# A change to a kernel

A Trainium2 kernel in Tile for eight cores. Each change is traced through the code before it is run; then its result is given, and at the end why.

## The inputs

From the reference program:

~~~python
kernel_name = 'mk_decoder_postln_d1_seqx_r4_727fcc'
~~~

The reference program's inputs, by name, type and shape, before any split over the cores:

~~~text
x: bfloat16 [8, 256, 256]
ctx_1024: bfloat16 [8, 256, 256]
L0_attn_Wqkv: bfloat16 [768, 256]
L0_attn_bqkv: bfloat16 [768]
L0_attn_Wo: bfloat16 [256, 256]
L0_attn_bo: bfloat16 [256]
L0_xattn_Wq: bfloat16 [256, 256]
L0_xattn_bq: bfloat16 [256]
L0_xattn_Wk: bfloat16 [256, 256]
L0_xattn_bk: bfloat16 [256]
L0_xattn_Wv: bfloat16 [256, 256]
L0_xattn_bv: bfloat16 [256]
L0_xattn_gamma: bfloat16 [256]
L0_xattn_beta: bfloat16 [256]
L0_ffn_w_router: bfloat16 [256, 8]
L0_ffn_wi: bfloat16 [8, 256, 1024]
L0_ffn_wo: bfloat16 [8, 1024, 256]
~~~

## The kernel

This version passes the check below. Parts that the changes do not touch are left out, as marked.

~~~python
import numpy as np
import concourse.bass as bass
from concourse import mybir
from concourse.kernels.custom_comms.operand import get_peer_info
from concourse.libnrt import ArmIdentity
BF = mybir.dt.bfloat16
F32 = mybir.dt.float32
I32 = mybir.dt.int32
U32 = mybir.dt.uint32
AF = mybir.ActivationFunctionType
ALU = mybir.AluOpType
AX = mybir.AxisListType
ALL8 = [list(range(8))]
CORES = ("core_a", "core_b", "hbm")
def input_shard_spec():
    return {
        "x": (CORES, None, None),
        "ctx_1024": (CORES, None, None),
        "L0_ffn_wi": (CORES, None, None),
        "L0_ffn_wo": (CORES, None, None),
    }
def kernel(tc, ins, outs):
# ... lines 23 to 29 left out
    ):
        def T(shape, dt, name):
            return sb.tile(shape, dt, name=name)
        def PS(shape, dt=F32):
            return pst.tile(shape, dt, name="ps", tag="ps")
        def bank(s, shape):
            return psc.tile(shape, F32, name="sc", tag="sc%d" % s)
        def mm(o, l, r, start, stop):
            nc.tensor.matmul(o, lhsT=l, rhs=r, start=start, stop=stop)
        def rows(ap):
            return ap.rearrange("(a p) f -> p a f", p=128)
        def load(eng, shape, name, src):
            t = T(shape, BF, name)
            eng.dma_start(out=t[:], in_=src)
            return t
# ... lines 45 to 55 left out
        c_n = load(nc.sync, [128, 2, 256], "c_n", rows(ins["ctx_1024"][0]))
        wx = {}
# ... lines 58 to 65 left out
        bx = {k: brow[:, i, :] for i, k in enumerate(("sv", "k", "v", "o", "q"))}
        bqcol = load(nc.sync, [128, 2], "bqcol", ins["L0_xattn_bq"].rearrange("(a p) -> p a", p=128))
# ... lines 68 to 74 left out
        NEG = -1.0e30
        def sel(o, i, pattern, op, base, cm, fill=0.0):
            nc.gpsimd.affine_select(out=o, in_=i, pattern=pattern, compare_op=op, fill=fill, base=base, channel_multiplier=cm)
# ... lines 78 to 81 left out
        ident = T([128, 128], BF, "ident")
# ... lines 83 to 92 left out
        mkE = T([128, 1], F32, "mkE")
        nc.vector.tensor_single_scalar(out=mkE[:], in_=pb[:], scalar=0.0, op=ALU.is_equal)
        mkO = T([128, 1], F32, "mkO")
        nc.vector.tensor_single_scalar(out=mkO[:], in_=pb[:], scalar=16.0, op=ALU.is_equal)
        ncau = T([128, 128], BF, "ncau")
# ... lines 98 to 103 left out
        mbnd = T([128, 64], BF, "mbnd")
# ... lines 105 to 107 left out
        va = T([128, 3, 16, 17], BF, "va")
        nc.gpsimd.memset(va[:, :, :, 16:17], 1.0)
        cva = T([128, 2, 16, 17], BF, "cva")
# ... lines 111 to 128 left out
        nc.gpsimd.memset(scg[:, 16:17], 0.0)
        def evac(eng, o, i):
            if eng == "v":
                nc.vector.tensor_copy(out=o, in_=i)
            else:
                nc.scalar.copy(out=o, in_=i)
        def transp(dst, srcs, eng="v"):
            p = PS([128, len(srcs), 128], BF)
            for i, s in enumerate(srcs):
                nc.tensor.transpose(p[:, i, :], s, ident[:])
            evac(eng, dst, p[:])
        def blocks(t):
            return [t[:, a, b * 128:(b + 1) * 128] for b in range(2) for a in range(2)]
        def sq(t):
            return t[:].rearrange("p b (a t) -> p b a t", a=2)
        def proj_N(W, src, t0, bias=None):
            p = PS([128, 256])
            mm(p[:], src[:, 0, t0:t0 + 128], W[:, 0, :], True, False)
            mm(p[:], src[:, 1, t0:t0 + 128], W[:, 1, :], False, bias is None)
            if bias is not None:
                mm(p[:], onesb[:, 0:128], bias, False, True)
            return p
        def heads(ap):
            return ap.rearrange("p (h d) -> p h d", d=16)
        def warm(n, src):
            w = PS([128, 256])
            for i in range(n):
                mm(w[:], src[:, 0:128], src[:, 0:256], True, True)
        def tp(srcs):
            p = PS([128, len(srcs), 128], BF)
            for i, s in enumerate(srcs):
                nc.tensor.transpose(p[:, i, :], s, ident[:])
            return p
        def proj_t(W, src, t, cols, bias=None):
            n = cols.stop - cols.start
            p = PS([128, n])
            o = t * 128
            mm(p[:], W[:, 0, o:o + 128], src[:, 0, cols], True, False)
            mm(p[:], W[:, 1, o:o + 128], src[:, 1, cols], False, bias is None)
            if bias is not None:
                mm(p[:], bias[:, o:o + 128], onesb[:, 0:n], False, True)
            return p
        def drain(*gens):
            for g in gens:
                for _ in g:
                    pass
        def step(g, n=1):
            for _ in range(n):
                next(g, None)
        xT = T([128, 2, 256], BF, "xT")
        wqT = T([128, 2, 256], BF, "wqT")
        wkT = T([128, 2, 256], BF, "wkT")
        wvT = T([128, 2, 256], BF, "wvT")
        woT = T([128, 2, 256], BF, "woT")
        qT = T([128, 2, 256], BF, "qT")
        kE = T([128, 2, 256], BF, "kE")
        kO = T([128, 2, 256], BF, "kO")
        ALLT = slice(0, 256)
        KW = (0, 0, 64, 128)
        VW = (0, 0, 1, 2)
        pt = T([128, 4, 4, 2, 2, 64], BF, "pt")
        pc = T([128, 3, 4, 2, 2, 128], BF, "pc")
        hsel = T([128, 16, 128], BF, "hsel")
        mS = T([128, 2, 256], BF, "mS")
        mC = T([128, 2, 256], BF, "mC")
        def minus_max(o, h, mT, c0, n, stop):
            for i in range(2):
                mm(o, hsel[:, h, :], mT[:, i, c0:c0 + n], False, stop and i == 1)
        def self_mask(a, s):
            sc = bank(s, [128, 2, 2, 2, 64])
            m = nslf[:, a, :, :].unsqueeze(2).to_broadcast([128, 2, 4, 64])
            mm(sc[:].rearrange("p q t r c -> p q (t r) c"), ident[:], m, True, False)
            return sc
        def self_scores(a, s, sc=None, safe=False):
            add = sc is not None
            if not add:
                sc = bank(s, [128, 2, 2, 2, 64])
            r = slice(32 * s, 32 * s + 32)
            for t, par, q2 in [(t, par, q2) for t in range(2) for par in range(2) for q2 in range(2)]:
                qb = a * 2 + q2
                o = sc[:, q2, t, par, :]
                last = not add or q2 + t + par == 3
                mm(o, (kE, kO)[par][r, t, KW[qb]:KW[qb] + 128], qT[r, t, qb * 64:qb * 64 + 64], not add, last and not safe)
                if safe:
                    minus_max(o, t * 8 + s * 2 + par, mS, qb * 64, 64, last)
            d = pt[:, s, a * 2:a * 2 + 2, :, :, :]
            nc.scalar.activation(out=d, in_=sc[:], func=AF.Exp, scale=0.25)
        def self_factor(s):
            d = pt[:, s, 2:4, :, :, :].rearrange("p q t r c -> p (q t r) c")
            nc.vector.tensor_tensor(out=d, in0=d, in1=mbnd[:].unsqueeze(1).to_broadcast([128, 8, 64]), op=ALU.mult)
        def cross_mask(ch, s):
            sc = bank(s, [128, 2, 2, 128])
            if ch != 1:
                mm(sc[:].rearrange("p t r c -> p (t r) c"), ident[:], ncau[:].unsqueeze(1).to_broadcast([128, 4, 128]), True, False)
            return sc
        def cross_scores(ch, s, sc, safe=False):
            kt, qt = ch // 2, (ch + 1) // 2
            r = slice(32 * s, 32 * s + 32)
            for t, par in [(t, par) for t in range(2) for par in range(2)]:
                last = ch == 1 or t + par == 2
                o = sc[:, t, par, :]
                mm(o, (ckE, ckO)[par][r, t, kt * 128:kt * 128 + 128], cqT[r, t, qt * 128:qt * 128 + 128], ch == 1, last and not safe)
                if safe:
                    minus_max(o, t * 8 + s * 2 + par, mC, qt * 128, 128, last)
            nc.scalar.activation(out=pc[:, ch, s, :, :, :], in_=sc[:], func=AF.Exp, scale=0.25)
        def stats_of(src):
            st = wk.tile([128, 6], F32, name="st")
            nc.vector.bn_stats(out=st[:], in_=src)
            mv = wk.tile([128, 2], F32, name="mv")
            nc.vector.bn_aggr(out=mv[:], in_=st[:])
            return mv
        def rstd_of(mv, pool=False, rs=None):
            if rs is None:
                rs = wk.tile([128, 1], F32, name="rs")[:]
            if pool:
                nc.gpsimd.tensor_scalar(out=rs, in0=mv[:, 1:2], scalar1=1e-5, scalar2=None, op0=ALU.add)
                nc.gpsimd.tensor_tensor(out=rs, in0=rs, in1=nhalf[:], op=ALU.pow)
                return rs
            nc.scalar.activation(out=rs, in_=mv[:, 1:2], func=AF.Ln, bias=epsb[:])
            nc.scalar.activation(out=rs, in_=rs, func=AF.Exp, scale=-0.5)
            return rs
        def normalize(dst, src, mv, rs):
            nc.vector.tensor_scalar(out=dst, in0=src, scalar1=mv[:, 0:1], scalar2=rs, op0=ALU.subtract, op1=ALU.mult)
        rzall = T([128, 4, 16], F32, "rzall")
        def weighted(dst, p, i):
            nc.vector.reciprocal(out=rzall[:, i, :], in_=p[:, :, 16])
            nc.vector.tensor_tensor(out=heads(dst), in0=p[:, :, 0:16], in1=rzall[:, i, :].unsqueeze(2).to_broadcast([128, 16, 16]), op=ALU.mult)
        def tp2(t, a):
            return tp([t[:, a, b * 128:(b + 1) * 128] for b in range(2)])
        y = T([128, 2, 256], BF, "y")
        yT = T([128, 2, 256], BF, "yT")
        x1 = T([128, 2, 256], BF, "x1")
        x1T = T([128, 2, 256], BF, "x1T")
        cqT = T([128, 2, 256], BF, "cqT")
        x1b = T([128, 2, 256], BF, "x1b")
        cq = T([128, 2, 256], BF, "cq")
        cT = T([128, 2, 256], BF, "cT")
        ckE = T([128, 2, 256], BF, "ckE")
        ckO = T([128, 2, 256], BF, "ckO")
# ... lines 268 to 271 left out
        coT = T([128, 2, 256], BF, "coT")
        uxs = T([128, 2, 8], F32, "uxs")
        rs1 = T([128, 2], F32, "rs1")
        rs2 = T([128, 2], F32, "rs2")
        lg = T([128, 2, 8], F32, "lg")
        mx = T([128, 2, 8], F32, "mx")
        ix = T([128, 2, 8], U32, "ix")
        def self_tail(a, fill=lambda n, src: None):
            tk = slice(a * 128, a * 128 + 128)
            p = PS([128, 16, 17])
            for s in range(4):
                if s == 2:
                    yield
                for q2 in range(2):
                    qb = a * 2 + q2
                    for t in range(2):
                        for par in range(2):
                            h = t * 8 + s * 2 + par
                            mm(p[64 * q2:64 * q2 + 64, h, :], pt[:, s, qb, t, par, :], va[:, VW[qb], h, :], True, True)
            yield
            weighted(y[:, a, :], p, a)
            yield
            p = tp2(y, a)
            nc.vector.tensor_copy(out=yT[:, :, tk], in_=p[:])
            yield
            p = PS([128, 256])
            mm(p[:], ident[:], x_n[:, a, :], True, False)
            mm(p[:], onesb[:, 0:128], bx["o"], False, False)
            mm(p[:], yT[:, 0, tk], woT[:, 0, :], False, False)
            mm(p[:], yT[:, 1, tk], woT[:, 1, :], False, True)
            yield
            mv = stats_of(p[:])
            rs = rstd_of(mv)
            yield
            normalize(x1[:, a, :], p[:], mv, rs)
            yield
            p = tp2(x1, a)
            nc.vector.tensor_copy(out=x1T[:, :, tk], in_=p[:])
            yield
            p0 = proj_t(wx["q"], x1T, 0, tk)
            p1 = proj_t(wx["q"], x1T, 1, tk)
            nc.scalar.activation(out=cqT[:, 0, tk], in_=p0[:], func=AF.Relu, bias=bqcol[:, 0:1])
            if a == 0:
                nc.scalar.activation(out=cqT[:, 1, tk], in_=p1[:], func=AF.Relu, bias=bqcol[:, 1:2])
            else:
                nc.vector.tensor_scalar(out=cqT[:, 1, tk], in0=p1[:], scalar1=bqcol[:, 1:2], scalar2=0.0, op0=ALU.add, op1=ALU.max)
            yield
        whl = T([128, 2, 2, 8], BF, "whl")
        ghl = T([128, 2, 2, 8], BF, "ghl")
        def split(dst, f):
            nc.gpsimd.tensor_copy(out=dst[:, 0, :, :], in_=f)
            nc.gpsimd.tensor_tensor(out=dst[:, 1, :, :], in0=f, in1=dst[:, 0, :, :], op=ALU.subtract)
        def centred(parts, name):
            p = PS([128, 2, 8])
            for b in range(2):
                for i, w in enumerate(parts):
                    mm(p[:, b, :], ident[:], w[:, b, :], i == 0, False)
                    for k in range(2):
                        mm(p[:, b, :], negm[:], w[:, k, :], False, i == len(parts) - 1 and k == 1)
            f = T([128, 2, 8], F32, name)
            nc.scalar.copy(out=f[:], in_=p[:])
            return f
        def router_weights():
            f = centred([wr[:]], "wcf")
            split(whl, f[:])
            g = T([128, 2, 8], F32, "gf")
            nc.gpsimd.tensor_tensor(out=g[:], in0=f[:], in1=gcol[:].unsqueeze(2).to_broadcast([128, 2, 8]), op=ALU.mult)
            gp = T([128, 2, 2, 8], BF, "gp")
            split(gp, g[:])
            yield
            f = centred([gp[:, 0], gp[:, 1]], "gcf")
            split(ghl, f[:])
            yield
        def cross_q(a):
            nc.gpsimd.tensor_tensor(out=x1b[:, a, :], in0=x1[:, a, :], in1=bet[:], op=ALU.add)
            tk = slice(a * 128, a * 128 + 128)
            for b in range(2):
                nc.gpsimd.tensor_scalar(out=x1bT[:, b, tk], in0=x1T[:, b, tk], scalar1=betcol[:, b:b + 1], scalar2=None, op0=ALU.add)
            p = proj_N(wx["q"], x1T, a * 128, bx["q"])
            nc.vector.tensor_scalar(out=cq[:, a, :], in0=p[:], scalar1=0.0, scalar2=None, op0=ALU.max)
        def cross_tail(a):
            p = PS([128, 16, 17])
            for s in range(4):
                if s == 2:
                    yield
                for t in range(2):
                    for par in range(2):
                        h = t * 8 + s * 2 + par
                        for ch in ((0,), (2, 1))[a]:
                            mm(p[:, h, :], pc[:, ch, s, t, par, :], cva[:, ch // 2, h, :], ch != 1, ch != 2)
            yield
            nc.vector.reciprocal(out=rzall[:, 2 + a, :], in_=p[:, :, 16])
            yield
            nc.vector.tensor_tensor(out=heads(co[:, a, :]), in0=p[:, :, 0:16], in1=rzall[:, 2 + a, :].unsqueeze(2).to_broadcast([128, 16, 16]), op=ALU.mult)
            yield
            nc.vector.tensor_tensor(out=co[:, a, :], in0=co[:, a, :], in1=cq[:, a, :], op=ALU.add)
            yield
            st = wk.tile([128, 6], F32, name="st")
            nc.vector.bn_stats(out=st[:], in_=co[:, a, :])
            yield
            mv = wk.tile([128, 2], F32, name="mv")
            nc.vector.bn_aggr(out=mv[:], in_=st[:])
            rs = rstd_of(mv, a == 0, rs1[:, a:a + 1])
            yield
            nc.vector.scalar_tensor_tensor(out=s2[:, a, :], in0=co[:, a, :], scalar=mv[:, 0:1], in1=gam[:], op0=ALU.subtract, op1=ALU.mult)
            yield
            nc.vector.scalar_tensor_tensor(out=s2[:, a, :], in0=s2[:, a, :], scalar=rs, in1=x1b[:, a, :], op0=ALU.mult, op1=ALU.add)
            yield
            st = wk.tile([128, 6], F32, name="st")
            nc.vector.bn_stats(out=st[:], in_=s2[:, a, :])
            yield
            mv = wk.tile([128, 2], F32, name="mv")
            nc.vector.bn_aggr(out=mv[:], in_=st[:])
            rs = rstd_of(mv, False, rs2[:, a:a + 1])
            yield
            if a == 0:
                nmr = wk.tile([128, 1], F32, name="nmr")
                nc.vector.tensor_scalar(out=nmr[:], in0=mv[:, 0:1], scalar1=rs, scalar2=-1.0, op0=ALU.mult, op1=ALU.mult)
                nc.scalar.activation(out=x2[:, a, :], in_=s2[:, a, :], func=AF.Identity, scale=rs, bias=nmr[:])
            else:
                normalize(x2[:, a, :], s2[:, a, :], mv, rs)
            yield
        def router(a):
            tk = slice(a * 128, a * 128 + 128)
            pu = PS([128, 8])
            for i in range(4):
                mm(pu[:], x1bT[:, i % 2, tk], whl[:, i // 2, i % 2, :], i == 0, i == 3)
            nc.scalar.copy(out=uxs[:, a, :], in_=pu[:])
            yield
            p = tp2(co, a)
            yield
            nc.vector.tensor_copy(out=coT[:, :, tk], in_=p[:])
            yield
            pu = PS([128, 8])
            for i in range(4):
                mm(pu[:], coT[:, i % 2, tk], ghl[:, i // 2, i % 2, :], i == 0, i == 3)
            yield
            nc.vector.scalar_tensor_tensor(out=lg[:, a, :], in0=pu[:], scalar=rs1[:, a:a + 1], in1=uxs[:, a, :], op0=ALU.mult, op1=ALU.add)
            yield
            nc.vector.max(out=mx[:, a, :], in_=lg[:, a, :])
            yield
            nc.vector.max_index(out=ix[:, a, :], in_max=mx[:, a, :], in_values=lg[:, a, :])
            yield
        def count_bad():
            f = rzall[:].rearrange("p i h -> p (i h)")
            cl = wk.tile([128, 64], F32, name="cl")
            nc.vector.tensor_scalar(out=cl[:], in0=f, scalar1=1e-25, scalar2=1e25, op0=ALU.max, op1=ALU.min)
            yield
            nc.vector.tensor_tensor(out=cl[:], in0=cl[:], in1=f, op=ALU.is_equal)
            yield
            bd = wk.tile([128, 1], F32, name="bd")
            nc.vector.tensor_reduce(out=bd[:], in_=cl[:], axis=AX.X, op=ALU.add)
            yield
            nc.vector.tensor_scalar(out=ix[:, 0, 7:8], in0=bd[:], scalar1=-1.0, scalar2=64.0, op0=ALU.mult, op1=ALU.add)
            yield
        x2all = T([128, 2, 8, 256], BF, "x2all")
        ixall = T([128, 8, 16], U32, "ixall")
        eid = T([128, 1], F32, "eid")
        M = T([128, 2, 2, 8], BF, "M")
        S = T([128, 32], F32, "S")
# ... lines 432 to 452 left out
        badi = T([1, 1], I32, "badi")
        bsum = T([128, 1], F32, "bsum")
        bsb = T([128, 1], BF, "bsb")
        pidg = nc.gpsimd.partition_id()
        nc.gpsimd.tensor_copy(out=eid[:], in_=iot8[:, bass.ds(pidg, 1)])
        def exchanges():
            return tc.collective(
                replica_groups=ALL8,
                shared_outs=[t[:] for t in (x2all, ixall, Pall, eoM, eoRall, oall)],
                sems=12,
            )
        def sender(cc, nsem):
            def bcast(dst, src, repeat="R p f -> S p R f", sizes=None):
                sem = next(nsem)
                inc = cc.remote_dma_broadcast_einops(dst, src, remote_sem=sem, repeat=repeat, sizes=sizes)
                cc.wait_inc(sem, inc, acquire=[dst])
            return bcast
        place = {}
        for k in range(128):
            ident_k = ArmIdentity(k, n=128)
            place[ident_k.logical] = ident_k.pa
        pieces = [(a, slice(i, i + n)) for a, i, n in ((0, 0, 32), (0, 32, 96), (1, 0, 64), (1, 64, 64))]
        def to_first(dst, src):
            sems = [next(nsem) for _ in range(4)]
            for arm in tc.SwitchCoreId([mybir.EngineType.Pool], n=128):
                r = arm.logical % 8
                base = arm.logical - r
                peer = get_peer_info(arm.pa, place[base])
                for i, (a, h) in enumerate(pieces):
                    cc.remote_dma(dst[h, a, r, :], src[h, a, :], remote_sem=sems[i], pid=peer.peer_pid, routing_id=peer.peer_routing_id, dma_engine_mask=peer.peer_dma_mask)
                if r == 0:
                    n = sum(bin(get_peer_info(place[base + q], arm.pa).peer_dma_mask).count("1") for q in range(8))
                    for i, (a, h) in enumerate(pieces):
                        cc.wait_inc(sems[i], n, acquire=[dst[h, a, :, :]])
        def moe(bcast, pid, pidt, first=False, fill=lambda n, src: None, late=iter(())):
            bcast(ixall[:], ix[:].rearrange("p a k -> p (a k)"))
# ... lines 489 to 491 left out
            Mf = M[:].rearrange("p g k j -> p (g k j)")
            nc.vector.tensor_tensor_scan(out=Sc[:], data0=scg[:], data1=Mf, initial=0.0, op0=ALU.mult, op1=ALU.add)
            p = PS([128, 32])
            mm(p[:], alow[:], Mf, True, False)
            mm(p[:], onesb[:, 0:128], Sc[:], False, True)
            fill(6, x2[:, 0, :])
            drain(late)
            bcast(x2all[:, 1, :, :], x2[:, 1, :])
            nc.vector.tensor_tensor(out=S[:], in0=p[:], in1=Mf, op=ALU.mult)
            Sv = S[:].rearrange("p (g k j) -> p g k j", g=2, k=2)
            nc.vector.tensor_tensor(out=Pf[:], in0=Sv[:, :, 0, :], in1=Sv[:, :, 1, :], op=ALU.add)
            def gates():
                nc.vector.tensor_tensor(out=lm[:], in0=lg[:], in1=mx[:, :, 0:1].to_broadcast([128, 2, 8]), op=ALU.subtract)
                yield
                for a in range(2):
                    nc.scalar.activation(out=pr_[:, a, :], in_=lm[:, a, :], func=AF.Exp, scale=rs2[:, a:a + 1], accum_out=zs[:, a:a + 1])
                yield
                nc.vector.reciprocal(out=zs[:], in_=zs[:])
                yield
                nc.vector.tensor_tensor(out=gt[:], in0=pr_[:], in1=zs[:].unsqueeze(2).to_broadcast([128, 2, 8]), op=ALU.mult)
            nc.scalar.copy(out=Pe[:], in_=Pf[:].rearrange("p g j -> p (g j)"))
            bcast(Pall[:], Pe[:])
            gate = gates()
            order = [(g, j) for a in range(2) for g in range(2) for j in range(a, 8, 2)]
            for n, (g, j) in enumerate(order):
# ... lines 517 to 519 left out
                elif n in (6, 11):
                    nc.scalar.activation(out=d, in_=iot[:], func=AF.Abs, scale=-1.0, bias=Pf[:, g, j:j + 1])
                    nc.scalar.activation(out=d, in_=d, func=AF.Relu, scale=-1.0, bias=1.0)
                else:
                    nc.vector.tensor_scalar(out=d, in0=iot[:], scalar1=Pf[:, g, j:j + 1], scalar2=None, op0=ALU.is_equal)
                if n == 7:
                    step(gate)
            drain(gate)
            nc.scalar.copy(out=Po[:, 1, :, :, :], in_=gt[:].unsqueeze(3).to_broadcast([128, 2, 8, 16]))
            p = [[PS([128, 160]) for _ in range(2)] for _ in range(2)]
            nc.gpsimd.tensor_copy(out=Po[:, 0, :, :, :], in_=Pall[:, :, bass.ds(pidg * 2, 2)].rearrange("p e a -> p a e").unsqueeze(3).to_broadcast([128, 2, 8, 16]))
            for n, (g, j) in enumerate(order):
                r, a = g * 4 + j // 2, j % 2
                for b in range(2):
                    mm(p[g][b][:], x2all[:, a, r, b * 128:b * 128 + 128], disp[:, g * 8 + j, :], j == 0, j == 7)
            p3 = [bank(a, [128, 256]) for a in range(2)]
            pp = bank(2, [128, 2, 2, 128])
            for j in range(2):
                for k in range(2):
                    mm(pp[:, j, k, :], Po[:, j, k, :, :].rearrange("p e q -> p (e q)"), ident[:], True, True)
            for a in range(2):
                mm(p3[a][:], ident[:], x2[:, a, :], True, False)
# ... lines 542 to 550 left out
            def weights():
                for k in range(10):
                    nc.vector.scalar_tensor_tensor(out=cwT[:, k, :, :], in0=prep[:, 0, :, :], scalar=slot[:, k:k + 1], in1=prep[:, 1, :, :], op0=ALU.is_equal, op1=ALU.mult)
                    yield
            def ffn1(c0, n, i, eng):
                p = PS([128, 2, n]) if i % 2 else bank(3 if i == 0 else 2, [128, 2, n])
                for j in range(2):
                    f = 2 * i + j
                    for b in range(2):
                        mm(p[:, j, :], wi[:, b, f * 128:f * 128 + 128], einT[:, b, c0:c0 + n], b == 0, b == 1)
                o = hT[:, 2 * i:2 * i + 2, c0:c0 + n]
                if eng == "s":
                    nc.scalar.activation(out=o, in_=p[:], func=AF.Relu)
                else:
                    nc.vector.tensor_scalar(out=o, in0=p[:], scalar1=0.0, scalar2=None, op0=ALU.max)
# ... lines 566 to 591 left out
            if first:
                p = PS([1, 1])
                mm(p[:], bsb[:], onesb[:, 0:1], True, True)
                nc.vector.tensor_copy(out=badi[:], in_=p[:])
            o_v = out.rearrange("r (a p) f -> a p r f", p=128)
            grp = pidt // 4
            def combine(a, *blocks):
                for k in blocks:
                    if k < 8:
                        e = eoM[:, k // 4, bass.ds(grp + (k % 4) * 2, 1), :]
                    else:
                        e = eoRall[:, bass.ds(grp * 2 + k - 8, 1), :]
                    mm(p3[a][:], cwT[:, k, a, :], e.rearrange("p g f -> p (g f)"), False, k == 9)
            combine(0, 0, 1, 2, 3)
            combine(1, 0, 1, 2, 3)
# ... lines 607 to 614 left out
            for a in range(2):
                if a == 0:
                    normalize(o3[:, a, :], p3[a][:], mv[a], rs[a])
                else:
                    nmr = wk.tile([128, 1], F32, name="nmr")
                    nc.vector.tensor_scalar(out=nmr[:], in0=mv[a][:, 0:1], scalar1=rs[a], scalar2=-1.0, op0=ALU.mult, op1=ALU.mult)
                    nc.scalar.activation(out=o3[:, a, :], in_=p3[a][:], func=AF.Identity, scale=rs[a], bias=nmr[:])
                if not first:
                    bcast(oall[:, a, :, :], o3[:, a, :])
            if first:
                to_first(oall, o3)
            for i, (a, h) in enumerate(pieces):
                (nc.sync, nc.scalar)[i % 2].dma_start(out=o_v[a][h], in_=oall[h, a, :, :])
        pid = nc.vector.partition_id()
        pidt = nc.tensor.partition_id()
        ENG = mybir.EngineType
        with exchanges() as cc, tc.manual_schedule(engines={ENG.PE, ENG.Activation, ENG.DVE}):
            nsem = iter(cc.sems)
            bcast = sender(cc, nsem)
            warm(13, onesb)
            p = tp(blocks(x_n))
            evac("v", sq(xT), p[:])
            p = tp(blocks(wq_a))
            evac("s", sq(wqT), p[:])
            p = tp(blocks(wk_a))
            evac("v", sq(wkT), p[:])
            q0, q1 = [proj_t(wqT, xT, t, ALLT) for t in range(2)]
            k0, k1 = [proj_t(wkT, xT, t, ALLT) for t in range(2)]
            nc.scalar.activation(out=qT[:, 0, :], in_=q0[:], func=AF.Identity, bias=bcol[:, 0:1])
            nc.vector.tensor_scalar(out=qT[:, 1, :], in0=q1[:], scalar1=bcol[:, 1:2], scalar2=None, op0=ALU.add)
            nc.vector.tensor_scalar(out=kE[:, 0, :], in0=k0[:], scalar1=mkE[:], scalar2=None, op0=ALU.mult)
            nc.vector.tensor_scalar(out=kO[:, 0, :], in0=k0[:], scalar1=mkO[:], scalar2=None, op0=ALU.mult)
            nc.scalar.activation(out=kE[:, 1, :], in_=k1[:], func=AF.Copy, scale=mkE[:])
            nc.scalar.activation(out=kO[:, 1, :], in_=k1[:], func=AF.Copy, scale=mkO[:])
            sc = [self_mask(0, s) for s in range(4)]
            p = tp(blocks(wv_a))
            evac("v", sq(wvT), p[:])
            for s in range(4):
                self_scores(0, s, sc[s])
            p = tp(blocks(c_n))
            evac("v", sq(cT), p[:])
            def self_v(i):
                p = proj_N(wvT, xT, 64 * i, bx["sv"])
                evac("v", va[:, i, :, 0:16], heads(p[:]))
            def ctx_k(t):
                p = proj_t(wx["k"], cT, t, ALLT, bx["k"])
                for o, m in ((ckE, mkE), (ckO, mkO)):
                    if t == 0:
                        nc.vector.tensor_scalar(out=o[:, t, :], in0=p[:], scalar1=0.0, scalar2=m[:], op0=ALU.max, op1=ALU.mult)
                    else:
                        nc.scalar.activation(out=o[:, t, :], in_=p[:], func=AF.Relu, scale=m[:])
            def ctx_v(i):
                p = proj_N(wx["v"], cT, i * 128, bx["v"])
                nc.vector.tensor_scalar(out=cva[:, i, :, 0:16], in0=heads(p[:]), scalar1=0.0, scalar2=None, op0=ALU.max)
            self_v(0)
            for s in range(2):
                self_scores(1, s)
            ctx_k(0)
            sc = [self_mask(1, s) for s in range(2, 4)]
            for s in range(2, 4):
                self_scores(1, s, sc[s - 2])
            for s in range(2):
                self_factor(s)
            rw = router_weights()
            t0, t1 = self_tail(0, warm), self_tail(1, warm)
            step(t0, 3)
            p = tp(blocks(wo_a))
            evac("v", sq(woT), p[:])
            self_v(1)
            step(t0)
            self_v(2)
            step(t0)
            step(t1, 2)
            step(t0)
            step(t1)
            ctx_k(1)
            sc = [cross_mask(0, s) for s in range(2)]
            step(t0)
            step(rw)
            step(t1)
            step(t0)
            step(t1)
            step(t0)
            step(t1)
            sc += [cross_mask(0, s) for s in range(2, 4)]
            for s in range(4):
                cross_scores(0, s, sc[s])
            step(t1)
            ctx_v(0)
            p = proj_N(wx["v"], cT, 128, bx["v"])
            sc = [cross_mask(2, 0)]
            step(t1)
            step(rw)
            nc.vector.tensor_scalar(out=cva[:, 1, :, 0:16], in0=heads(p[:]), scalar1=0.0, scalar2=None, op0=ALU.max)
            sc += [cross_mask(2, 1)]
            step(t1)
            cross_q(0)
            cb = count_bad()
            c0, c1, r0, r1 = cross_tail(0), cross_tail(1), router(0), router(1)
            sc += [cross_mask(2, s) for s in range(2, 4)]
            for s in range(4):
                cross_scores(2, s, sc[s])
            step(c0, 2)
            sc = [cross_mask(1, s) for s in range(4)]
            for s in range(2):
                cross_scores(1, s, sc[s])
            step(c0, 3)
            step(r0)
            step(r0, 2)
            step(c0, 2)
            warm(3, xT[:, 0, :])
            cross_q(1)
            step(c0)
            warm(3, xT[:, 0, :])
            for s in range(2, 4):
                cross_scores(1, s, sc[s])
            step(r0)
            step(r1)
            step(c1)
            step(c0, 2)
            step(c1)
            warm(10, xT[:, 0, :])
            step(c1)
            step(c0)
            step(c1)
            step(cb)
            step(c1)
            step(c0)
            bcast(x2all[:, 0, :, :], x2[:, 0, :])
# ... lines 744 to 749 left out
            step(cb)
            warm(4, xT[:, 0, :])
            step(r1, 2)
            step(r0)
# ... lines 754 to 757 left out
            step(cb)
            moe(bcast, pid, pidt, True, warm, c1)
        bad = nc.values_load(badi[0:1, 0:1])
        with tc.If(bad > 0):
# ... lines 762 to 770 left out
            def row_max(a, q, kk, mask, mT):
                m = wk.tile([128, 16], F32, name="m")
                for t, s, par in [(t, s, par) for t in range(2) for s in range(4) for par in range(2)]:
                    h = t * 8 + s * 2 + par
                    r = slice(32 * s, 32 * s + 32)
                    p = PS([128, 256])
                    mm(p[:], ident[:], mask, True, False)
                    mm(p[:], q[r, t, a * 128:a * 128 + 128], kk[par][r, t, :], False, True)
                    nc.vector.tensor_reduce(out=m[:, h:h + 1], in_=p[:], axis=AX.X, op=ALU.max)
                nc.vector.tensor_scalar(out=m[:], in0=m[:], scalar1=-1.0, scalar2=None, op0=ALU.mult)
                hl = wk.tile([128, 2, 16], BF, name="hl")
                nc.vector.tensor_copy(out=hl[:, 0, :], in_=m[:])
                nc.vector.tensor_tensor(out=hl[:, 1, :], in0=m[:], in1=hl[:, 0, :], op=ALU.subtract)
                p = PS([16, 2, 128], BF)
                for i in range(2):
                    nc.tensor.transpose(p[:, i, :], hl[:, i, :], ident[:])
                nc.vector.tensor_copy(out=mT[0:16, :, a * 128:a * 128 + 128], in_=p[:])
            with exchanges() as cc:
                bcast = sender(cc, iter(cc.sems))
                for a in range(2):
                    row_max(a, qT, (kE, kO), mq[:, 0, a, :], mS)
                    for s in range(4):
                        self_scores(a, s, self_mask(a, s), True)
                    drain(self_tail(a))
                    cross_q(a)
                for a in range(2):
                    row_max(a, cqT, (ckE, ckO), mq[:, 1, a, :], mC)
                for ch in range(3):
                    for s in range(4):
# ... lines 800 to 808 left out
~~~

## The check

Each version is built for the chip and then run in the instruction-level simulator with its race detector on. The run must end, and the outputs must be finite and agree with the reference within bounds. A version can fail by a data race, a semaphore race, a deadlock, NaN or inf, wrong values, a read of memory that it has not written, or a refusal by the build. The simulator fills memory that was never written with NaN and refuses most reads of bytes that still belong to an earlier tile. Tile gives a tile its slot at its first write; tiles of one tag take their slots in the order in which the code first writes them, while other ready work may be reordered; a deadlock over slots is found when the kernel is built. The race detector takes semaphore waits and drains, with what follows from them, as order. Queue order serves between TensorE's matmuls and transposes, except in the row-tile case below; on another engine it does not order a compute instruction's write after an earlier compute instruction's read, whatever the distance. It also counts as data races, when nothing orders them, two engines on one PSUM bank and 32-partition quadrant, reads included; two matmuls from different row tiles of one tiling mode into one bank and quadrant; and two Pool instructions in which different Q7 cores both read or both write the same 16 partitions, the cores being counted from each operand's start partition. A wait on an engine's compute instruction covers its earlier compute instructions. Most reads of SBUF or PSUM bytes last written under another tensor's name are refused, padding included.

## Change 1, to the kernel above

~~~diff
--- before.py
+++ after.py
@@ -194,43 +194,49 @@
         def minus_max(o, h, mT, c0, n, stop):
             for i in range(2):
                 mm(o, hsel[:, h, :], mT[:, i, c0:c0 + n], False, stop and i == 1)
-        def self_mask(a, s):
-            sc = bank(s, [128, 2, 2, 2, 64])
+        def self_mask(a, u):
+            sc = bank(u, [128, 2, 2, 2, 64])
             m = nslf[:, a, :, :].unsqueeze(2).to_broadcast([128, 2, 4, 64])
-            mm(sc[:].rearrange("p q t r c -> p q (t r) c"), ident[:], m, True, False)
+            mm(sc[:].rearrange("p q s r c -> p q (s r) c"), ident[:], m, True, False)
             return sc
-        def self_scores(a, s, sc=None, safe=False):
+        def self_probs(a, u):
+            s0 = u % 2 * 2
+            return pt[:, s0:s0 + 2, a * 2:a * 2 + 2, u // 2, :, :].rearrange("p s q r c -> p q s (r c)")
+        def self_scores(a, u, sc=None, safe=False):
             add = sc is not None
             if not add:
-                sc = bank(s, [128, 2, 2, 2, 64])
-            r = slice(32 * s, 32 * s + 32)
-            for t, par, q2 in [(t, par, q2) for t in range(2) for par in range(2) for q2 in range(2)]:
+                sc = bank(u, [128, 2, 2, 2, 64])
+            t = u // 2
+            for i, par, q2 in [(i, par, q2) for i in range(2) for par in range(2) for q2 in range(2)]:
+                s = u % 2 * 2 + i
+                r = slice(32 * s, 32 * s + 32)
                 qb = a * 2 + q2
-                o = sc[:, q2, t, par, :]
-                last = not add or q2 + t + par == 3
+                o = sc[:, q2, i, par, :]
+                last = not add or q2 + i + par == 3
                 mm(o, (kE, kO)[par][r, t, KW[qb]:KW[qb] + 128], qT[r, t, qb * 64:qb * 64 + 64], not add, last and not safe)
                 if safe:
                     minus_max(o, t * 8 + s * 2 + par, mS, qb * 64, 64, last)
-            d = pt[:, s, a * 2:a * 2 + 2, :, :, :]
-            nc.scalar.activation(out=d, in_=sc[:], func=AF.Exp, scale=0.25)
-        def self_factor(s):
-            d = pt[:, s, 2:4, :, :, :].rearrange("p q t r c -> p (q t r) c")
-            nc.vector.tensor_tensor(out=d, in0=d, in1=mbnd[:].unsqueeze(1).to_broadcast([128, 8, 64]), op=ALU.mult)
-        def cross_mask(ch, s):
-            sc = bank(s, [128, 2, 2, 128])
+            nc.scalar.activation(out=self_probs(a, u), in_=sc[:].rearrange("p q s r c -> p q s (r c)"), func=AF.Exp, scale=0.25)
+        def self_factor(u):
+            for i in range(2):
+                d = pt[:, u % 2 * 2 + i, 2:4, u // 2, :, :]
+                nc.vector.tensor_tensor(out=d, in0=d, in1=mbnd[:].unsqueeze(1).unsqueeze(1).to_broadcast([128, 2, 2, 64]), op=ALU.mult)
+        def cross_mask(ch, u):
+            sc = bank(u, [128, 2, 2, 128])
             if ch != 1:
-                mm(sc[:].rearrange("p t r c -> p (t r) c"), ident[:], ncau[:].unsqueeze(1).to_broadcast([128, 4, 128]), True, False)
+                mm(sc[:].rearrange("p s r c -> p (s r) c"), ident[:], ncau[:].unsqueeze(1).to_broadcast([128, 4, 128]), True, False)
             return sc
-        def cross_scores(ch, s, sc, safe=False):
-            kt, qt = ch // 2, (ch + 1) // 2
-            r = slice(32 * s, 32 * s + 32)
-            for t, par in [(t, par) for t in range(2) for par in range(2)]:
-                last = ch == 1 or t + par == 2
-                o = sc[:, t, par, :]
+        def cross_scores(ch, u, sc, safe=False):
+            kt, qt, t, s0 = ch // 2, (ch + 1) // 2, u // 2, u % 2 * 2
+            for i, par in [(i, par) for i in range(2) for par in range(2)]:
+                s = s0 + i
+                r = slice(32 * s, 32 * s + 32)
+                last = ch == 1 or i + par == 2
+                o = sc[:, i, par, :]
                 mm(o, (ckE, ckO)[par][r, t, kt * 128:kt * 128 + 128], cqT[r, t, qt * 128:qt * 128 + 128], ch == 1, last and not safe)
                 if safe:
                     minus_max(o, t * 8 + s * 2 + par, mC, qt * 128, 128, last)
-            nc.scalar.activation(out=pc[:, ch, s, :, :, :], in_=sc[:], func=AF.Exp, scale=0.25)
+            nc.scalar.activation(out=pc[:, ch, s0:s0 + 2, t, :, :], in_=sc[:], func=AF.Exp, scale=0.25)
         def stats_of(src):
             st = wk.tile([128, 6], F32, name="st")
             nc.vector.bn_stats(out=st[:], in_=src)
@@ -279,12 +285,12 @@
         def self_tail(a, fill=lambda n, src: None):
             tk = slice(a * 128, a * 128 + 128)
             p = PS([128, 16, 17])
-            for s in range(4):
-                if s == 2:
+            for t in range(2):
+                if t:
                     yield
                 for q2 in range(2):
                     qb = a * 2 + q2
-                    for t in range(2):
+                    for s in range(4):
                         for par in range(2):
                             h = t * 8 + s * 2 + par
                             mm(p[64 * q2:64 * q2 + 64, h, :], pt[:, s, qb, t, par, :], va[:, VW[qb], h, :], True, True)
@@ -311,9 +317,7 @@
             p0 = proj_t(wx["q"], x1T, 0, tk)
             p1 = proj_t(wx["q"], x1T, 1, tk)
             nc.scalar.activation(out=cqT[:, 0, tk], in_=p0[:], func=AF.Relu, bias=bqcol[:, 0:1])
-            if a == 0:
-                nc.scalar.activation(out=cqT[:, 1, tk], in_=p1[:], func=AF.Relu, bias=bqcol[:, 1:2])
-            else:
+            if True:
                 nc.vector.tensor_scalar(out=cqT[:, 1, tk], in0=p1[:], scalar1=bqcol[:, 1:2], scalar2=0.0, op0=ALU.add, op1=ALU.max)
             yield
         whl = T([128, 2, 2, 8], BF, "whl")
@@ -351,10 +355,10 @@
             nc.vector.tensor_scalar(out=cq[:, a, :], in0=p[:], scalar1=0.0, scalar2=None, op0=ALU.max)
         def cross_tail(a):
             p = PS([128, 16, 17])
-            for s in range(4):
-                if s == 2:
+            for t in range(2):
+                if t:
                     yield
-                for t in range(2):
+                for s in range(4):
                     for par in range(2):
                         h = t * 8 + s * 2 + par
                         for ch in ((0,), (2, 1))[a]:
@@ -396,7 +400,7 @@
             pu = PS([128, 8])
             for i in range(4):
                 mm(pu[:], x1bT[:, i % 2, tk], whl[:, i // 2, i % 2, :], i == 0, i == 3)
-            nc.scalar.copy(out=uxs[:, a, :], in_=pu[:])
+            evac("vs"[a], uxs[:, a, :], pu[:])
             yield
             p = tp2(co, a)
             yield
@@ -459,7 +463,7 @@
             return tc.collective(
                 replica_groups=ALL8,
                 shared_outs=[t[:] for t in (x2all, ixall, Pall, eoM, eoRall, oall)],
-                sems=12,
+                sems=13,
             )
         def sender(cc, nsem):
             def bcast(dst, src, repeat="R p f -> S p R f", sizes=None):
@@ -471,9 +475,9 @@
         for k in range(128):
             ident_k = ArmIdentity(k, n=128)
             place[ident_k.logical] = ident_k.pa
-        pieces = [(a, slice(i, i + n)) for a, i, n in ((0, 0, 32), (0, 32, 96), (1, 0, 64), (1, 64, 64))]
+        pieces = [(a, slice(i, i + n)) for a, i, n in ((0, 0, 32), (0, 32, 32), (0, 64, 64), (1, 0, 64), (1, 64, 64))]
         def to_first(dst, src):
-            sems = [next(nsem) for _ in range(4)]
+            sems = [next(nsem) for _ in pieces]
             for arm in tc.SwitchCoreId([mybir.EngineType.Pool], n=128):
                 r = arm.logical % 8
                 base = arm.logical - r
@@ -638,99 +642,104 @@
             evac("s", sq(wqT), p[:])
             p = tp(blocks(wk_a))
             evac("v", sq(wkT), p[:])
-            q0, q1 = [proj_t(wqT, xT, t, ALLT) for t in range(2)]
-            k0, k1 = [proj_t(wkT, xT, t, ALLT) for t in range(2)]
+            q0 = proj_t(wqT, xT, 0, ALLT)
+            k0 = proj_t(wkT, xT, 0, ALLT)
+            q1 = proj_t(wqT, xT, 1, ALLT)
+            k1 = proj_t(wkT, xT, 1, ALLT)
             nc.scalar.activation(out=qT[:, 0, :], in_=q0[:], func=AF.Identity, bias=bcol[:, 0:1])
+            nc.vector.tensor_scalar(out=kE[:, 0, :], in0=k0[:], scalar1=mkE[:], scalar2=None, op0=ALU.mult)
+            nc.scalar.activation(out=kO[:, 0, :], in_=k0[:], func=AF.Copy, scale=mkO[:])
             nc.vector.tensor_scalar(out=qT[:, 1, :], in0=q1[:], scalar1=bcol[:, 1:2], scalar2=None, op0=ALU.add)
-            nc.vector.tensor_scalar(out=kE[:, 0, :], in0=k0[:], scalar1=mkE[:], scalar2=None, op0=ALU.mult)
-            nc.vector.tensor_scalar(out=kO[:, 0, :], in0=k0[:], scalar1=mkO[:], scalar2=None, op0=ALU.mult)
             nc.scalar.activation(out=kE[:, 1, :], in_=k1[:], func=AF.Copy, scale=mkE[:])
-            nc.scalar.activation(out=kO[:, 1, :], in_=k1[:], func=AF.Copy, scale=mkO[:])
-            sc = [self_mask(0, s) for s in range(4)]
+            nc.vector.tensor_scalar(out=kO[:, 1, :], in0=k1[:], scalar1=mkO[:], scalar2=None, op0=ALU.mult)
+            sc = [self_mask(0, u) for u in range(2)]
+            for u in range(2):
+                self_scores(0, u, sc[u])
+            sc += [self_mask(0, u) for u in range(2, 4)]
             p = tp(blocks(wv_a))
             evac("v", sq(wvT), p[:])
-            for s in range(4):
-                self_scores(0, s, sc[s])
-            p = tp(blocks(c_n))
-            evac("v", sq(cT), p[:])
+            for u in range(2, 4):
+                self_scores(0, u, sc[u])
             def self_v(i):
                 p = proj_N(wvT, xT, 64 * i, bx["sv"])
-                evac("v", va[:, i, :, 0:16], heads(p[:]))
+                evac("s" if i == 1 else "v", va[:, i, :, 0:16], heads(p[:]))
             def ctx_k(t):
                 p = proj_t(wx["k"], cT, t, ALLT, bx["k"])
                 for o, m in ((ckE, mkE), (ckO, mkO)):
-                    if t == 0:
-                        nc.vector.tensor_scalar(out=o[:, t, :], in0=p[:], scalar1=0.0, scalar2=m[:], op0=ALU.max, op1=ALU.mult)
-                    else:
-                        nc.scalar.activation(out=o[:, t, :], in_=p[:], func=AF.Relu, scale=m[:])
+                    nc.scalar.activation(out=o[:, t, :], in_=p[:], func=AF.Relu, scale=m[:])
             def ctx_v(i):
                 p = proj_N(wx["v"], cT, i * 128, bx["v"])
                 nc.vector.tensor_scalar(out=cva[:, i, :, 0:16], in0=heads(p[:]), scalar1=0.0, scalar2=None, op0=ALU.max)
             self_v(0)
-            for s in range(2):
-                self_scores(1, s)
-            ctx_k(0)
-            sc = [self_mask(1, s) for s in range(2, 4)]
-            for s in range(2, 4):
-                self_scores(1, s, sc[s - 2])
-            for s in range(2):
-                self_factor(s)
-            rw = router_weights()
+            p = tp(blocks(c_n))
+            evac("v", sq(cT), p[:])
+            for u in range(2):
+                self_scores(1, u)
             t0, t1 = self_tail(0, warm), self_tail(1, warm)
-            step(t0, 3)
+            step(t0)
+            sc = [self_mask(1, u) for u in range(2, 4)]
+            for u in range(2, 4):
+                self_scores(1, u, sc[u - 2])
+            for u in range(2):
+                self_factor(u)
+            step(t0, 2)
             p = tp(blocks(wo_a))
-            evac("v", sq(woT), p[:])
+            evac("s", sq(woT), p[:])
             self_v(1)
             step(t0)
             self_v(2)
+            ctx_k(0)
             step(t0)
             step(t1, 2)
             step(t0)
             step(t1)
             ctx_k(1)
-            sc = [cross_mask(0, s) for s in range(2)]
+            sc = [cross_mask(0, u) for u in range(2)]
             step(t0)
-            step(rw)
             step(t1)
             step(t0)
             step(t1)
             step(t0)
             step(t1)
-            sc += [cross_mask(0, s) for s in range(2, 4)]
-            for s in range(4):
-                cross_scores(0, s, sc[s])
+            for u in range(2):
+                cross_scores(0, u, sc[u])
+            sc += [cross_mask(0, u) for u in range(2, 4)]
+            for u in range(2, 4):
+                cross_scores(0, u, sc[u])
             step(t1)
             ctx_v(0)
-            p = proj_N(wx["v"], cT, 128, bx["v"])
-            sc = [cross_mask(2, 0)]
             step(t1)
+            ctx_v(1)
+            step(t1)
+            rw = router_weights()
             step(rw)
-            nc.vector.tensor_scalar(out=cva[:, 1, :, 0:16], in0=heads(p[:]), scalar1=0.0, scalar2=None, op0=ALU.max)
-            sc += [cross_mask(2, 1)]
-            step(t1)
+            sc = [cross_mask(2, u) for u in range(2)]
+            for u in range(2):
+                cross_scores(2, u, sc[u])
             cross_q(0)
             cb = count_bad()
             c0, c1, r0, r1 = cross_tail(0), cross_tail(1), router(0), router(1)
-            sc += [cross_mask(2, s) for s in range(2, 4)]
-            for s in range(4):
-                cross_scores(2, s, sc[s])
+            sc += [cross_mask(2, u) for u in range(2, 4)]
+            for u in range(2, 4):
+                cross_scores(2, u, sc[u])
             step(c0, 2)
-            sc = [cross_mask(1, s) for s in range(4)]
-            for s in range(2):
-                cross_scores(1, s, sc[s])
+            sc = [cross_mask(1, u) for u in range(4)]
+            for u in range(2):
+                cross_scores(1, u, sc[u])
+            step(rw)
             step(c0, 3)
             step(r0)
             step(r0, 2)
             step(c0, 2)
             warm(3, xT[:, 0, :])
+            for u in range(2, 4):
+                cross_scores(1, u, sc[u])
             cross_q(1)
             step(c0)
-            warm(3, xT[:, 0, :])
-            for s in range(2, 4):
-                cross_scores(1, s, sc[s])
             step(r0)
             step(r1)
             step(c1)
+            warm(3, xT[:, 0, :])
             step(c0, 2)
             step(c1)
             warm(10, xT[:, 0, :])
~~~

### Trace

1. The diff, hunk by hunk.
   - Scores, masks, factor (banks `sc0`..`sc3`, `pt`, `pc`): the argument changes from `s` (row group) to `u`. A bank now holds one `t` and two row groups, `s = u % 2 * 2 + i`.
   - `self_tail`, `cross_tail`: the outer loop is now `t`, the inner one `s`.
   - `cqT[:, 1, tk]` always on Vector; `uxs` evacuated by Vector for a=0.
   - `sems=13`; `pieces` has five entries; `to_first` takes one semaphore per piece.
   - Main body: q/k projections reordered, engines of `kO`, `va`, `ckE`/`ckO` and `woT` changed, `ctx_v(1)`, `rw`, `warm`, masks and scores moved.

2. Shapes in `self_probs`. `pt` is [128, 4, 4, 2, 2, 64] (s, qb, t, par, c). For a=0, u=0: `pt[:, 0:2, 0:2, 0, :, :]`, rearranged to p q s (r c). The (r c) pair is contiguous (64 then 1), so it merges to 128. The source `sc[:].rearrange("p q s r c -> p q s (r c)")` has the same shape [128, 2, 2, 128]. Element (q2, i, par) lands at `pt[s0+i, a*2+q2, t, par]`, and `self_tail` reads `pt[:, s, qb, t, par, :]`. For u=3, a=1: s0=2, t=1, qb 2..3; the same agreement. The reindexing gives the right values.

3. `self_factor(u)` for u=0,1 covers s=0..3, t=0, qb 2..3. The operand `mbnd` becomes [128, 2, 2, 64], equal to `d`. The blocks without an added mask are `self_scores(1, u)` for u in 0, 1, the same set; u=2,3 receive `self_mask(1, u)`. Each block is masked exactly once.

4. Cross: `pc[:, ch, s0:s0 + 2, t, :, :]` is [128, 2, 2, 128], like `sc`. The flag `last = ch == 1 or i + par == 2` marks i=1, par=1. Index mapping is closed by `cross_tail` reading `pc[:, ch, s, t, par, :]`.

5. Which row tiles write each score bank? Before, `self_scores(a, s)` used `r = slice(32 * s, 32 * s + 32)` for all of its matmuls, so bank `sc%d` of s had one K=32 row tile, plus the K=128 mask. Now:
   `s = u % 2 * 2 + i`, `r = slice(32 * s, 32 * s + 32)`, `o = sc[:, q2, i, par, :]`.
   First trip, u=0: i=0 gives s=0, partitions 0..31, four matmuls (par, q2); i=1 gives s=1, partitions 32..63, four more. All eight write tile `sc0`. Its size is 2·2·2·64·4 = 2048 bytes per partition, one whole bank. The stationary operand `kE[r, t, KW[qb]:KW[qb] + 128]` has 128 columns, so each output covers all four quadrants. Middle trip, u=1: s=2 and s=3, partitions 64..95 and 96..127, into `sc1`. Last, u=3: s=2, 3 into `sc3`.

6. Does anything order i=0's last matmul before i=1's first? Between `self_scores`' two values of i, with `safe` False, there is no other instruction: the fourth matmul of s=0 is followed directly by the first of s=1. The row position follows from the operands' start partition, as the Trainium skill's TensorE page states, and K=32 matmuls in distinct row groups run concurrently. The PSUM page gives the rule that different row tiles must not access one PSUM bank at the same time, that software must keep them apart, and that two such writes raise a collision or silently wrong sums. Columns being disjoint (i selects them) does not help, since the conflict is by bank and quadrant.

7. Could Tile insert a semaphore there? Both instructions are on TensorE, and Tile gives two TensorE instructions on one tile queue order only. The check states that queue order does not serve across row tiles. The slot release of the bank and the Exp after all eight matmuls are waits around the group; neither falls between i=0 and i=1. Both operands come from the same `kE`, `kO`, `qT` planes (same t), ready before the group's first matmuls at the latest for par=1, so no new data wait falls at the i boundary either: the i=0 pass has already read `kE[.., t, ..]` and `kO[.., t, ..]`. The suspicion is followed to a PSUM conflict.

8. Is the K=128 mask matmul a separator? It precedes all eight and uses the full array, so it stands before i=0, not between the two row tiles. `self_scores(1, u)` for u=0,1 has no mask at all. Not a separator.

9. `cross_scores` repeats the fault: u=0 writes s=0 then s=1 rows into bank 0, 128 output partitions, two matmuls (par 0, 1) each, with nothing between.

10. Slots. q0, k0, q1, k1 are four live `ps` tiles, as many as before in another order. The `t0` tile is now first written before `self_scores(1, 2)`, which uses only `sc` tags. No new cycle shows; the `ps` count itself is in left-out lines.

11. Steps of the generators. t0 takes 1, 2, then six singles = 9; its ninth writes `cqT` for a=0 before `cross_scores(0, 0)`. t1 takes 2, then seven singles = 9; its last precedes `cross_scores(2, 0)`, which reads qt=1. `self_v(1)` and `self_v(2)` precede `step(t1, 2)`. `rw`'s first step writes `whl` and its second `ghl`, both before `step(r0)`. The reads follow their writers.

12. Engines. `k0` and `k1` are each read by Vector and ScalarE in one bank; the skill's collision rule covers reads, but Tile orders two engines on one bank within a tile, so this is only slower. `ctx_k` as Relu with `scale=m[:]`: m is 0 or 1, so relu(m·x) = m·relu(x). PSUM is never given to Pool. These are legal.

13. Semaphores: `to_first` takes five where it took four, and `sems` grows from 12 to 13. Each piece keeps its own; slices 0:32, 32:64, 64:128 cover a=0. The final DMA loop iterates the same `pieces`. Balanced.

14. Forecast: the build should go through and values would be right by index, but the two row tiles in one bank, with no wait between them, should be reported at the first score group, on every schedule, since program order inside the group is fixed. That outranks anything else seen.

Verdict before the run: it fails with a data race (chance of passing: 4 in 100).

### Result

The version failed with a data race.

~~~text
concourse.bass_interp.WorkerRaceCondition: Worker process crashed during simulation: 1 (exit code 1), 2 (exit code 1), 3 (exit code 1), 4 (exit code 1), 5 (exit code 1), 6 (exit code 1), 7 (exit code 1), 8 (exit code 1)
Worker 1 raised bass_rust.PsumBankConflict: PSUM bank conflict (core 0): PE WRITE(sc_339) and the earlier PE WRITE(sc_339) both use PSUM bank 0, partitions 0-31, and nothing orders them: the earlier instruction is PE instruction #78 and engine PE is only synchronized with PE instructions through #58. PSUM collision: two Tensor Engine matmuls from different row tiles (stationary operands at SBUF partitions 0 and 32, tiling mode 32x128) write the same PSUM bank quadrant (partitions 0-127 and 0-127) without ordering. The PE array runs different row tiles of one tiling mode concurrently; on trn2 t [cut]
Prior Instruction I-346 :  PE Matmult out=[dt.float32@sc_339_set+320:[[512, 128], [1, 64]]] in=[dt.bfloat16@qT_216_set+64:[[512, 32], [1, 64]], dt.bfloat16@kO_218_set:[[512, 32], [1, 128]]] start_tensor_calc=False stop_tensor_calc=False tile_size=(32, 128) tile_position=(0, 0) ldweights=False  layer=timed_kernel
Current Instruction I-347 :  PE Matmult out=[dt.float32@sc_339_set+128:[[512, 128], [1, 64]]] in=[dt.bfloat16@qT_216_set+16384:[[512, 32], [1, 64]], dt.bfloat16@kE_217_set+16384:[[512, 32], [1, 128]]] start_tensor_calc=False stop_tensor_calc=False tile_size=(32, 128) tile_position=(32, 0) ldweights=False  layer=timed_kernel
Prior Instruction Traceback:
File "kernel.py", line 657, in kernel
self_scores(0, u, sc[u])
File "kernel.py", line 216, in self_scores
mm(o, (kE, kO)[par][r, t, KW[qb]:KW[qb] + 128], qT[r, t, qb * 64:qb * 64 + 64], not add, last and not safe)
File "kernel.py", line 38, in mm
nc.tensor.matmul(o, lhsT=l, rhs=r, start=start, stop=stop)
~~~

## Trying a fix

Steps 5 to 7 found this fault, and step 9 its twin in `cross_scores`. I-346 (#78, `kO`, row position 0) is s=0's last matmul in `sc_339`; I-347 (`kE`, position 32) is s=1's first; PE is synchronized only through #58.

~~~diff
--- before.py
+++ after.py
@@ -197,10 +197,9 @@
         def self_mask(a, u):
             sc = bank(u, [128, 2, 2, 2, 64])
-            m = nslf[:, a, :, :].unsqueeze(2).to_broadcast([128, 2, 4, 64])
-            mm(sc[:].rearrange("p q s r c -> p q (s r) c"), ident[:], m, True, False)
+            self_mask_half(a, sc, 0)
             return sc
-        def self_probs(a, u):
-            s0 = u % 2 * 2
-            return pt[:, s0:s0 + 2, a * 2:a * 2 + 2, u // 2, :, :].rearrange("p s q r c -> p q s (r c)")
+        def self_mask_half(a, sc, i):
+            m = nslf[:, a, :, :].unsqueeze(2).to_broadcast([128, 2, 2, 64])
+            mm(sc[:, :, i, :, :], ident[:], m, True, False)
         def self_scores(a, u, sc=None, safe=False):
             add = sc is not None
@@ -208,14 +207,17 @@
                 sc = bank(u, [128, 2, 2, 2, 64])
             t = u // 2
-            for i, par, q2 in [(i, par, q2) for i in range(2) for par in range(2) for q2 in range(2)]:
+            for i in range(2):
                 s = u % 2 * 2 + i
                 r = slice(32 * s, 32 * s + 32)
-                qb = a * 2 + q2
-                o = sc[:, q2, i, par, :]
-                last = not add or q2 + i + par == 3
-                mm(o, (kE, kO)[par][r, t, KW[qb]:KW[qb] + 128], qT[r, t, qb * 64:qb * 64 + 64], not add, last and not safe)
-                if safe:
-                    minus_max(o, t * 8 + s * 2 + par, mS, qb * 64, 64, last)
-            nc.scalar.activation(out=self_probs(a, u), in_=sc[:].rearrange("p q s r c -> p q s (r c)"), func=AF.Exp, scale=0.25)
+                if add and i == 1:
+                    self_mask_half(a, sc, 1)
+                for par, q2 in [(par, q2) for par in range(2) for q2 in range(2)]:
+                    qb = a * 2 + q2
+                    o = sc[:, q2, i, par, :]
+                    last = not add or q2 + par == 2
+                    mm(o, (kE, kO)[par][r, t, KW[qb]:KW[qb] + 128], qT[r, t, qb * 64:qb * 64 + 64], not add, last and not safe)
+                    if safe:
+                        minus_max(o, t * 8 + s * 2 + par, mS, qb * 64, 64, last)
+                nc.scalar.activation(out=pt[:, s, a * 2:a * 2 + 2, t, :, :], in_=sc[:, :, i, :, :], func=AF.Exp, scale=0.25)
         def self_factor(u):
             for i in range(2):
@@ -225,17 +227,22 @@
             sc = bank(u, [128, 2, 2, 128])
             if ch != 1:
-                mm(sc[:].rearrange("p s r c -> p (s r) c"), ident[:], ncau[:].unsqueeze(1).to_broadcast([128, 4, 128]), True, False)
+                cross_mask_half(sc, 0)
             return sc
+        def cross_mask_half(sc, i):
+            mm(sc[:, i, :, :], ident[:], ncau[:].unsqueeze(1).to_broadcast([128, 2, 128]), True, False)
         def cross_scores(ch, u, sc, safe=False):
             kt, qt, t, s0 = ch // 2, (ch + 1) // 2, u // 2, u % 2 * 2
-            for i, par in [(i, par) for i in range(2) for par in range(2)]:
+            for i in range(2):
                 s = s0 + i
                 r = slice(32 * s, 32 * s + 32)
-                last = ch == 1 or i + par == 2
-                o = sc[:, i, par, :]
-                mm(o, (ckE, ckO)[par][r, t, kt * 128:kt * 128 + 128], cqT[r, t, qt * 128:qt * 128 + 128], ch == 1, last and not safe)
-                if safe:
-                    minus_max(o, t * 8 + s * 2 + par, mC, qt * 128, 128, last)
-            nc.scalar.activation(out=pc[:, ch, s0:s0 + 2, t, :, :], in_=sc[:], func=AF.Exp, scale=0.25)
+                if ch != 1 and i == 1:
+                    cross_mask_half(sc, 1)
+                for par in range(2):
+                    last = ch == 1 or par == 1
+                    o = sc[:, i, par, :]
+                    mm(o, (ckE, ckO)[par][r, t, kt * 128:kt * 128 + 128], cqT[r, t, qt * 128:qt * 128 + 128], ch == 1, last and not safe)
+                    if safe:
+                        minus_max(o, t * 8 + s * 2 + par, mC, qt * 128, 128, last)
+                nc.scalar.activation(out=pc[:, ch, s, t, :, :], in_=sc[:, i, :, :], func=AF.Exp, scale=0.25)
         def stats_of(src):
             st = wk.tile([128, 6], F32, name="st")
~~~

Each row group now ends in its own Exp. Tile makes the second group's first write into the same bank wait for that Exp, which waited for the first group's matmuls. Each half has its own mask and closed accumulation group, so a second start harms no pending sum. No tile or space is added. The remaining risk is a fault that the collision hid, in semaphores or left-out lines; it weighs moderately. Chance of passing: 82 in 100.

The patched version passed the check.

The pass confirms that an Exp between the two row groups orders them in both score functions. It does not test the self and cross hunks apart, and the patched version was not run on a chip. The patch cures the fault, giving up the single Exp per unit, `self_probs`, the early mask of the second half and any overlap of the two groups. The forecast's "Each half has its own mask" is false for `self_scores(1, u)` with u below 2 and for ch 1: those halves have no mask, and each matmul starts its own group.

## Why change 1 failed

The deciding rule is in the check, in the message and in the Trainium skill's PSUM page: different row tiles of one tiling mode may not write one bank and quadrant together, and software must keep them apart. Before the change `r` was fixed by `s` ahead of the loop, so each score bank held one row tile beside the full-array mask. A chip would be harmed too: the skill reports error 1004 at four or more fp32 columns per matmul, and the two reported matmuls write 64 each.

The trace in hindsight. The forecast before the first run was right, by the right cause. Steps 5 to 7 decided it.

Step 11's counts hold. `self_tail` has nine segments and the ninth writes `cqT`; t0 gets 1, 2 and six single steps before `cross_scores(0, 0)`, and t1 gets 2 and seven single steps before `cross_scores(2, 0)`.

Step 10 left the `ps` count to unprinted lines. The failing version reached the simulation, so the build found no deadlock over slots. The patched version passed with the new order of slots and steps and the fifth piece of `to_first` in place, so none of them hid a fault that the check finds.

To carry over. When scores are regrouped over PSUM banks, list the start partitions of the operands of every matmul into each bank; two row groups of one tiling mode in one bank and quadrant need a wait or an explicit drain between them, disjoint columns notwithstanding.
